# A change to a kernel

A Trainium2 kernel in raw Bass. Each change is traced through the code before it is run; then its result is given, and at the end why.

## The inputs

From the reference program:

~~~python
kernel_name = 'mk_gnn_resnorm_d4_gnn_r64_5759e9'
~~~

The reference program's inputs, by name, type and shape:

~~~text
x: float32 [100000, 32]
src: int32 [25000]
dst: int32 [25000]
edge_attr3_2x32: float32 [25000, 2, 32]
edge_attr_3: float32 [25000, 3]
edge_attr_32: float32 [25000, 32]
edge_weight: float32 [25000]
L0_gnn_w1: float32 [1, 64]
L0_gnn_b1: float32 [64]
L0_gnn_w2: float32 [64, 384]
L0_gnn_b2: float32 [384]
L2_gnn_W1: float32 [96, 64]
L2_gnn_b1: float32 [64]
L2_gnn_W2: float32 [64, 32]
L2_gnn_b2: float32 [32]
L3_gnn_W1: float32 [32, 32]
L3_gnn_b1: float32 [32]
L3_gnn_W2s: float32 [32, 64]
L3_gnn_b2s: float32 [64]
L3_gnn_W2d: float32 [32, 64]
L3_gnn_b2d: float32 [64]
L3_gnn_attn: float32 [1, 2, 32]
~~~

## The kernel

This version passes the check below. Parts that the changes do not touch are left out, as marked.

~~~python
from contextlib import ExitStack
from functools import partial
from math import pi, sqrt
import concourse.bass as bass
from concourse import mybir
N_NODES, FEAT = 100000, 32
N_EDGES = 25000
P = 128
T = -(-N_EDGES // P)
E_PAD = P * T
FULL = N_EDGES // T
EVEN = FULL // 16 * 16
# ... lines 13 to 15 left out
HI = -(-(N_NODES >> LOG_LO) // 16) * 16
# ... lines 17 to 26 left out
ENDS = 8
# ... lines 28 to 31 left out
FIRST_OUT = [12, 24]
TOP = -(-T // 8) * 8
SLOTS = 2
# ... lines 35 to 37 left out
GATHER_CHUNK = 28
CHUNKS = T // GATHER_CHUNK
SHORT_AFTER = 5
HIST_UNITS = GATHER_CHUNK // 2
HIST_SLOTS = HIST_UNITS // 2
QUADS = T // 4
EARLY = CHUNKS - 1
# ... lines 45 to 51 stand in the diff
D_CHUNKS = N_NODES // (P * D_ROWS)
D_TAIL = N_NODES - D_CHUNKS * P * D_ROWS
TAIL_P, TAIL_ROWS = D_TAIL // 4, 4
# ... lines 55 to 57 left out
D_UNITS = D_ROWS // UNIT_ROWS
# ... lines 59 to 69 left out
def gnn_kernel(nc, x, src, dst, r_feat, rel, edge_attr, edge_weight, w1, b1, w2, b2,
               m_w1, m_b1, m_w2, m_b2, g_w1, g_b1, g_w2s, g_b2s, g_w2d, g_b2d, attn, out):
    f32, i32, f16 = mybir.dt.float32, mybir.dt.int32, mybir.dt.float16
    ALU, ACT, AX = mybir.AluOpType, mybir.ActivationFunctionType, mybir.AxisListType.X
    with ExitStack() as ctx:
# ... lines 75 to 86 left out
        A_dst = sb("A_dst", [P, T, FEAT])
# ... lines 88 to 91 left out
        def edge_rows(words, width):
            return words[:, 0:T * width].rearrange("p (t f) -> p t f", f=width)
        msg_words = sb("A_msg", [P, T * (FEAT + 1) + 4])
        tmp_words = sb("A_tmp", [P, T * (FEAT + 1)])
        A_msg, msg_wide = edge_rows(msg_words, FEAT), edge_rows(msg_words, FEAT + 1)
# ... lines 97 to 142 left out
        idx_next = sb("idx_next", [P, T], i32)
# ... lines 144 to 186 left out
        src_rows = [sem(f"src_rows_{c}") for c in range(CHUNKS)]
        dst_rows = [sem(f"dst_rows_{c}") for c in range(CHUNKS)]
# ... lines 189 to 204 left out
        table_ready, table_stored = sem("table_ready"), sem("table_stored")
# ... lines 206 to 211 left out
        first_hop_ready, first_hop_out = sem("first_hop_ready"), sem("first_hop_out")
        sums2_in = [sem(f"sums2_in_{c}") for c in range(CHUNKS)]
        short_in = sem("short_in")
        acc_ready = sem("acc_ready")
        sums_in = [sem(f"sums_in_{c}") for c in range(CHUNKS)]
# ... lines 217 to 233 left out
        f_centered, f_squared, f_var, f_std = sem("f_centered"), sem("f_squared"), sem("f_var"), sem("f_std")
# ... lines 235 to 265 left out
        kept, run, before, run_end, spare = cv(P, T), cv(P, T), cv(P, T), cv(P, T), cv(P, TOP)
# ... lines 267 to 301 left out
        edge_no = small2[:, 0, :].bitcast(i32)
# ... lines 303 to 311 left out
        def bcast(ap, n):
            return ap.unsqueeze(len(ap.shape)).to_broadcast(list(ap.shape) + [n])
# ... lines 314 to 317 left out
        def pipeline(eng, *steps, after={}, loop=False, head=0):
            lag = len(steps) - 1
            def turn(i, parity):
                for k, step in enumerate(steps):
                    if step is None or isinstance(i, int) and not 0 <= i - k < QUADS:
# ... lines 323 to 325 left out
            while i < QUADS + lag:
                end = min([t for t in after if t >= i] + [QUADS - 1]) + 1
                pairs = (end - i) // 2
                if loop and i > lag + head and i % 2 == 0 and pairs > 1:
# ... lines 330 to 333 left out
                else:
                    turn(i, i % 2)
                    i += 1
# ... lines 337 to 349 stand in the diff
        def maxima_until(c):
            return weights_until(c) + ENDS if c >= 0 else 0
        assert maxima_until(EARLY - 1) < T
        HOOKS = dict(soft_max=12, exp_scores=13, weights=13, exp_rows=14, normalise=15, turn=16, take_turned=17, product=18,
                     take_product=19, sums=20, add=21, square=22, variance=23, root=24, scale=25)
        def in_time(hooks):
            after, late = {}, []
            last = QUADS + SLOTS - 1
            timed = [(CHUNK_QUADS * c + HOOKS[name], partial(part, c)) for name, part, chunks in hooks for c in chunks]
            for t, step in sorted(timed, key=lambda hook: hook[0]):
                if t <= last:
                    after.setdefault(t, []).append(step)
# ... lines 362 to 371 stand in the diff
                for step, lag, times in steps:
# ... lines 373 to 378 stand in the diff
                body(0, 0, 0, P, D_ROWS)
                body(1, 0, 1, P, D_ROWS)
                first = 1
            if last > first:
                with eng.Fori(first, last) as i:
                    body(i * 2, i, 0, P, D_ROWS)
                    body(i * 2 + 1, i, 1, P, D_ROWS)
            if tail:
                body(D_CHUNKS - 1, D_CHUNKS // 2, 0, P, D_ROWS)
                body(D_CHUNKS, D_CHUNKS // 2, 1, TAIL_P, TAIL_ROWS)
        def node_rows(ap, c, parts):
            if parts == P:
                return ap[bass.ds(c * (P * D_ROWS), P * D_ROWS), :].rearrange("(p r) f -> p r f", p=P)
            return ap[D_CHUNKS * P * D_ROWS:N_NODES, :].rearrange("(p r) f -> p r f", p=parts)
        def node_units(slot, n_rows):
            if n_rows == TAIL_ROWS:
                return [(0, slot, TAIL_ROWS)]
# ... lines 396 to 398 left out
        def _(sp):
# ... lines 400 to 417 left out
            sp.dma_start(wide[:, 0:T * FEAT], flat(A_dst[:])).then_inc(zeros_stored, 16)
            sp.dma_start(wide[:, T * FEAT:], A_dst[:, 0:T // FEAT + 1, :].rearrange("p t f -> p (t f)")[:, 0:T]).then_inc(zeros_stored, 16)
            for zeroed in (edge_sums, edge_sums2, tables[2]):
                sp.dma_start(zeroed.rearrange(main3, t=T), A_dst[:]).then_inc(zeros_stored, 16)
# ... lines 422 to 437 left out
            def x_parts(c):
                return (P, D_ROWS) if c < D_CHUNKS else (TAIL_P, TAIL_ROWS)
            def load_x(c):
                parts, n_rows = x_parts(c)
                if c >= X_SLOTS:
                    sp.wait_ge(x_copied, c - X_SLOTS + 1)
                sp.dma_start(x_in[0:parts, c % X_SLOTS, 0:n_rows, :], node_rows(x, c, parts)).then_inc(x_loaded[c % X_SLOTS], 16)
            def store_x(c):
                parts, n_rows = x_parts(c)
                sp.wait_ge(x_copied, c + 1)
                sp.dma_start(node_rows(x_pos, c, parts), x_out[0:parts, c % XP_SLOTS, 0:n_rows, :]
# ... lines 449 to 458 left out
            full_rows = D_CHUNKS * P * D_ROWS
            sp.dma_start(node_pos[:, 0:D_CHUNKS * D_ROWS].rearrange("p (c r) -> p c r", r=D_ROWS),
                         pos_table[0:full_rows, :].rearrange("(c p r) a -> p c (r a)", p=P, r=D_ROWS)).then_inc(node_pos_in, 16)
            sp.dma_start(node_pos[0:TAIL_P, D_CHUNKS * D_ROWS:D_CHUNKS * D_ROWS + TAIL_ROWS],
                         pos_table[full_rows:N_NODES, :].rearrange("(p r) a -> p (r a)", r=TAIL_ROWS)).then_inc(node_pos_in, 16)
            for c in range(D_CHUNKS + 1):
                store_x(c)
                if c + X_SLOTS <= D_CHUNKS:
# ... lines 467 to 473 stand in the diff
                sp.dma_start(n_x[0:parts, slot, 0:n_rows, :], node_rows(x, c, parts)).then_inc(n_loaded[slot], 16)
            sp.wait_ge(short_ready, 1)
            n = sp.value_load(n_short[0:1, 0:1], min_val=0, max_val=T)
            sp.wait_ge(gather_ok, 2)
            node_chunks(sp, load_nodes, 0, 1, False)
            exchange(0, tmp_wide)
            ahead = [1] + [last + 1 for _, last, _ in NODE_PAIRS[:2]] + [D_CHUNKS // 2]
            node_chunks(sp, load_nodes, ahead[0], ahead[1], False)
            sp.wait_ge(table_ready, parts_until(1))
# ... lines 483 to 487 left out
            node_chunks(sp, load_nodes, ahead[1], ahead[2], False)
            sp.wait_ge(table_ready, parts_until(2))
            with sp.If(n2 > FEW2):
                sp.dma_start(tables[2].rearrange(main3, t=T), A_msg).then_inc(table_stored, 16)
            with sp.Else():
                sp.dma_start(tables[2].rearrange(main3, t=T)[:, 0:FEW2, :], A_msg[:, FEW:FEW + FEW2, :]).then_inc(table_stored, 16)
            node_chunks(sp, load_nodes, ahead[2], ahead[3], True)
# ... lines 495 to 497 left out
            for c in range(CHUNKS):
                sp.dma_start(chunk(A_msg, c), chunk(edge_sums.rearrange(main3, t=T), c)).then_inc(sums_in[c], 16)
            sp.wait_ge(hop_done, 16 * FEWEST2 * 3)
            sp.wait_ge(short_in, 5)
            for c in range(CHUNKS):
                sp.dma_start(chunk(A_tmp, c), chunk(edge_sums2.rearrange(main3, t=T), c)).then_inc(sums2_in[c], 16)
            exchange(3, A_dst)
            for a, b in PIECES:
# ... lines 506 to 512 stand in the diff
                for a, b in PIECES:
                    sp.dma_start(rf[a:b, slot], edges[a * T:b * T, :].rearrange("(p t) f -> p t f", t=T)
# ... lines 515 to 518 left out
            assert REST % 4 == 0 and true_quads % 2 == 1 and QUADS % 2 == 1
# ... lines 520 to 524 left out
            for i in range((true_quads + 1) // 2, QUADS // 2):
                for slot in range(SLOTS):
                    load_rf(i * 2 + slot, slot, 0)
            load_rf(QUADS - 1, 0, 0)
            sp.wait_ge(scattered, 16 * T)
        @block.gpsimd
        def _(pool):
# ... lines 532 to 552 left out
            pool.affine_select(out=ident[:], in_=ident[:], compare_op=ALU.not_equal, fill=1.0, base=0,
# ... lines 554 to 597 left out
            for k in range(XP_SLOTS):
                pool.wait_ge(x_stored[k], 16 * len(range(k, D_CHUNKS + 1, XP_SLOTS)))
# ... lines 600 to 645 left out
            pool.wait_ge(table_stored, 16 * parts_until(0))
            pool.wait_ge(gather_ok, 2)
            short_columns(take_short(lambda t: msg_wide[:, t, :], tables[0], idx_short), few_done, range(FEWEST),
                          keep=lambda t: max(t - 24, 0) // 15)
            first_out = put_short(edge_sums, out_short, lambda t: A_sum[:, t, :])
            pool.wait_ge(first_hop_ready, 1)
            short_columns(first_out, first_hop_out, range(FIRST_OUT[0]))
            pool.wait_ge(table_stored, 16 * parts_until(1))
# ... lines 654 to 659 stand in the diff
            second_columns(take_short(lambda t: A_msg[:, t, :], tables[2], idx2))
            short_columns(first_out, first_hop_out, range(FIRST_OUT[1], FEWEST))
            pool.wait_ge(acc_ready, 1)
            second_columns(put_short(edge_sums2, out2, lambda t: A_tmp[:, t, :]))
            for k in (3, 4):
                pool.wait_ge(table_stored, 16 * parts_until(k))
                pool.wait_ge(gather_ok, k + 2)
                for q in range(QUADS):
# ... lines 668 to 676 left out
                    first = 4 * (quad_of(q) if k == 3 else q)
                    gather(lambda t: A_src[:, t, :], tables[k], pos_i, edge_limit, lambda t: here,
                           range(first, first + 4))
            for slot in range(SLOTS):
                pool.wait_ge(n_stored[slot], 16 * (D_CHUNKS // 2 + 1))
            for i, c in enumerate(LAST_ORDER):
                pool.wait_ge(final_ready, i + 1)
                for t in range(c * GATHER_CHUNK, (c + 1) * GATHER_CHUNK):
                    pool.indirect_dma_start(
                        out=out, out_offset=bass.IndirectOffsetOnAxis(ap=out_i[:, t:t + 1], axis=0),
                        in_=A_dst[:, t, :], in_offset=None, bounds_check=node_limit,
                        oob_is_err=False).then_inc(scattered, 16)
        @block.scalar
        def _(act):
            done = {"root": 0, "square": 0, "norm": 0}
            def next_root(scale, bias=None):
                done["root"] += 1
                act.wait_ge(var_ready, done["root"])
# ... lines 695 to 702 stand in the diff
                def take_root(i):
                    act.wait_ge(f_var, base + i + 1)
                    nc.scalar.activation(chunk(std, order[i]), chunk(stat, order[i]), ACT.Sqrt, scale=scale,
                                         bias=bias[:]).then_inc(f_std, 1)
                return square, take_root
            def norm(of, scale=1.0 / FEAT, bias=eps_t):
                in_turn(*norm_steps(of, scale=scale, bias=bias))
            def next_square(of):
                done["square"] += 1
                act.wait_ge(centered, done["square"])
# ... lines 713 to 715 left out
            for i in range(T // GATHER_CHUNK):
                for k in range(HIST_UNITS):
# ... lines 718 to 723 left out
                    nc.scalar.activation(lo_hot[:, 2 * slot + 1, :], far, ACT.Relu, scale=-1.0,
                                         bias=ones[:, 0:1]).then_inc(lo_ready, 1)
            def copy_x(c):
                parts, n_rows = (P, D_ROWS) if c < D_CHUNKS else (TAIL_P, TAIL_ROWS)
                to = x_out[0:parts, c % XP_SLOTS, 0:n_rows, :]
# ... lines 729 to 734 left out
                nc.scalar.copy(to[:, :, FEAT], node_pos[0:parts, c * D_ROWS:c * D_ROWS + n_rows])
                nc.scalar.copy(to[:, :, 0:FEAT], x_in[0:parts, c % X_SLOTS, 0:n_rows, :]).then_inc(x_copied, 1)
# ... lines 737 to 758 left out
            for u in range(T // 2):
# ... lines 760 to 763 left out
                nc.scalar.activation(hidT[:, u % PAIRS_DEEP, :], ew_all[:, q % EW_SLOTS, slot * 2 * P:(slot + 1) * 2 * P], ACT.Relu,
                                     bias=b1col[:], scale=w1col[:]).then_inc(hid_ready, 1)
# ... lines 766 to 770 left out
            norm(A_dst, ONE_VAR / FEAT, one_eps)
            act.wait_ge(gather_ok, 2)
            nc.scalar.copy(msg_wide[:, FEW:T, 0:FEAT], same[:, 0:1].unsqueeze(2).to_broadcast([P, T - FEW, FEAT])).then_inc(msg_cleared, 1)
# ... lines 774 to 776 left out
            def unit_sizes(c, j):
                return c % SLOTS, P if c < D_CHUNKS else TAIL_P, c * D_UNITS + j
            def bring_rows(c, j, s, nr):
                slot, parts, u = unit_sizes(c, j)
                width = (nr // 4) * parts
                act.wait_ge(n_turned, u + (1 + SLOTS * D_UNITS))
                act.wait_ge(n_mm, u + 1)
                nc.scalar.copy(n_xT[:, s, 0:width], banks[s][:, 0:width]).then_inc(n_xt, 1)
            def take_products(i, c, j, s, nr):
                slot, parts, u = unit_sizes(c, j)
                n, r = nr * FEAT, j * UNIT_ROWS
                act.wait_ge(n_mm, u + (1 + SLOTS))
                nc.scalar.activation(n_q[0:parts, slot, r:r + nr, :].rearrange("p r f -> p (r f)"),
                                     node_products(i, 0)[0:parts, 0:n], ACT.Square)
                if j == 0 and c >= SLOTS:
                    act.wait_ge(n_stored[slot], c // SLOTS * 16)
                nc.scalar.copy(n_o[0:parts, slot, r:r + nr, :].rearrange("p r f -> p (r f)"),
                               node_products(i, 1)[0:parts, 0:n]).then_inc(n_bank, 1)
            def node_norms(c):
                slot = c % SLOTS
                parts, n_rows = (P, D_ROWS) if c < D_CHUNKS else (TAIL_P, TAIL_ROWS)
                var, dev = n_s[0:parts, 4 * slot, 0:n_rows], n_s[0:parts, 4 * slot + 1, 0:n_rows]
                def node_root(k, scale, eps):
                    act.wait_ge(n_var, c * 2 + k)
                    nc.scalar.activation(dev, var, ACT.Sqrt, scale=scale, bias=eps[0:parts]).then_inc(n_std, 1)
                def node_square(half):
                    rows = slice(half * (n_rows // 2), (half + 1) * (n_rows // 2))
                    act.wait_ge(n_z, 2 * c + half + 1)
                    nc.scalar.activation(n_q[0:parts, slot, rows, :], n_o[0:parts, slot, rows, :],
                                         ACT.Square).then_inc(n_zsq, 1)
                def node_store():
                    node_root(2, 1.0 / FEAT, eps_t)
                    act.wait_ge(n_out, c + 1)
# ... lines 810 to 817 stand in the diff
                for i in range(len(units) + NODE_LAG):
                    if i < len(units):
                        bring_rows(*units[i])
                    if norms:
                        norms.pop(0)()
                    k = i - NODE_LAG
                    if k >= 0:
                        take_products(k, *units[k])
                        if k + 1 == len(units) or units[k + 1][0] != units[k][0]:
# ... lines 827 to 836 stand in the diff
            norm(A_dst)
            for slot in range(SLOTS):
                act.wait_ge(n_stored[slot], 16 * (D_CHUNKS // 2 + 1))
# ... lines 840 to 844 left out
                nc.scalar.copy(catT[:, slot, :], banks[slot][0:96, :]).then_inc(e_catT, 1)
            def hidden(q, slot):
                act.wait_ge(e_h, q + (1 + SLOTS))
# ... lines 848 to 866 stand in the diff
            act.wait_ge(table_stored, 16 * parts_until(4))
            def copy_turned3(q, slot):
                act.wait_ge(a_turned, q + (1 + SLOTS))
                act.wait_ge(a_mm, q + 1)
                nc.scalar.copy(catT3[:, slot, :], banks[slot][0:HF + 1, :]).then_inc(a_catT, 1)
            def slope(q, slot):
                act.wait_ge(a_mm, q + (1 + SLOTS))
                act.wait_ge(a_used, q + 1)
                nc.scalar.activation(leaky[:, slot], banks[2 + slot][:].rearrange("p (t g) -> p t g", t=4)
                                     [:, :, HF:2 * HF], ACT.Copy, scale=NEG_SLOPE).then_inc(a_act, 1)
                act.wait_ge(res_mm, q + (1 + SLOTS))
                nc.scalar.copy(A_dst[:, bass.ds(q * 4, 4), :], banks[4 + slot][:, 0:P].rearrange("p (t f) -> p t f", f=FEAT)
# ... lines 879 to 882 left out
            def exp_scores(c):
                act.wait_ge(exp_req, c + 1)
                at = slice(weights_until(c - 1), weights_until(c))
                nc.scalar.activation(pair_c[:, at, :], pair_c[:, at, :], ACT.Exp).then_inc(exp_done, 1)
            def exp_last_scores():
                act.wait_ge(exp_req, EARLY + 1)
                nc.scalar.activation(pair_c[:, 0:ENDS, :], pair_c[:, 0:ENDS, :], ACT.Exp)
                at = slice(weights_until(EARLY - 1), T)
# ... lines 891 to 894 left out
            def take_turned(width, n):
                act.wait_ge(msg_turned, n)
                if width > 512:
                    nc.scalar.copy(msgT[:, 512:width], banks[7][:, 0:width - 512])
                width = min(width, 512)
                nc.scalar.copy(msgT[:, 0:width], banks[6][:, 0:width]).then_inc(msg_T, 1)
            def take_product(columns, n):
                act.wait_ge(msg_mm, n)
                to = A_msg[:, columns, :].rearrange("p t f -> p (t f)")
                width = min(to.shape[1], 512)
                if to.shape[1] > 512:
                    nc.scalar.copy(to[:, 512:], banks[7][:, 0:to.shape[1] - 512])
                nc.scalar.copy(to[:, 0:width], banks[6][:, 0:width]).then_inc(msg_out, 1)
            def take_sums(c):
                act.wait_ge(msg_mm, c + 1)
                if c == 0:
                    act.wait_ge(run_ready, 1)
# ... lines 912 to 918 stand in the diff
            def columns_of(c):
                return slice(c * GATHER_CHUNK, (c + 1) * GATHER_CHUNK)
            first, early = slice(0, ENDS), range(EARLY)
            square, take_root = norm_steps(A_dst, A_msg, LAST_ORDER)
            n_long_reg = act.value_load(n_long[0:1, 0:1], min_val=0, max_val=E_PAD)
            with act.If(n_long_reg > ENDS):
# ... lines 925 to 939 left out
                in_turn(square, take_root)
            with act.Else():
                after, late = in_time([
# ... lines 943 to 945 left out
                    ("square", lambda c: square(c - 1), early[1:]), ("root", lambda c: take_root(c - 1), early[1:])])
                pipeline(act, None, copy_turned3, slope, after=after)
                for part in late:
                    part()
# ... lines 950 to 955 left out
                take_product(first, EARLY + 2)
                for i in (CHUNKS - 2, CHUNKS - 1):
                    square(i)
                    take_root(i)
# ... lines 960 to 962 left out
        def _(pe):
# ... lines 964 to 966 left out
            def seam(width):
                seams["n"] += 1
                pe.wait_ge(ends_ready, 3 + seams["n"])
                turn(banks[6][0:width, 0:P], end_col[:, 0:width], P).then_inc(ends_turned, 1)
                pe.wait_ge(carry_ready, seams["n"])
                turn(banks[7][:, 0:width], seam_shift[0:width, :], width).then_inc(carry_turned, 1)
            pe.wait_ge(consts_ready, 1)
            half = HI // 2
# ... lines 975 to 996 left out
            for h in range(2):
                of = node_count[:, h * half:(h + 1) * half]
                nc.tensor.matmul(banks[2 + h][:, 0:half], upto, of, start=True, stop=True)
                last = nc.tensor.matmul(banks[4 + h][:, 0:half], all_ones, of, start=True, stop=True)
# ... lines 1001 to 1031 left out
            turn(banks[6][0:1, 0:P], spare[:, 0:1], P).then_inc(count_turned, 1)
            for i in range(SHORT_AFTER * GATHER_CHUNK // 4, QUADS):
                radial_pair(i)
# ... lines 1035 to 1042 stand in the diff
                    slot, parts = c % SLOTS, P if c < D_CHUNKS else TAIL_P
                    if j == 0:
                        pe.wait_ge(n_loaded[slot], c // SLOTS * 16 + 16)
                    pe.wait_ge(n_xt, c * D_UNITS + (j + 1))
                    for k in range(nr // 4):
                        r = j * UNIT_ROWS + 4 * k
                        last = turn(banks[s][:, k * parts:(k + 1) * parts],
                                    n_x[0:parts, slot, r:r + 4, :].rearrange("p r f -> p (r f)"), parts)
                    last.then_inc(n_turned, 1)
                def products(i, c, j, s, nr):
                    parts, u = P if c < D_CHUNKS else TAIL_P, c * D_UNITS + j
                    pe.wait_ge(n_xt, u + (1 + SLOTS))
                    pe.wait_ge(n_bank, u + 1)
                    for k in range(nr // 4):
                        for w in range(2):
                            last = nc.tensor.matmul(node_products(i, w)[0:parts, k * P:(k + 1) * P],
                                                    n_xT[:, s, k * parts:(k + 1) * parts],
                                                    nodes_w[:, w * P:(w + 1) * P], start=True, stop=True)
                    last.then_inc(n_mm, 1)
                turn_rows(*units[0])
                for i, unit in enumerate(units):
                    if i + 1 < len(units):
                        turn_rows(*units[i + 1])
# ... lines 1066 to 1076 stand in the diff
            pe.sem_inc(e_turned, SLOTS)
            pe.sem_inc(e_h, SLOTS)
            pe.sem_inc(e_v, SLOTS)
# ... lines 1080 to 1097 left out
            pipeline(pe, turn_cat, first_product, second_product, after={SEAM_TURN: [lambda: seam(32)]})
# ... lines 1099 to 1138 left out
            after, late = in_time([("turn", lambda c: turn_messages(c * GATHER_CHUNK, CHUNK_QUADS, c + 1), early),
                                   ("product", lambda c: message_product(CHUNK_QUADS, c + 1), early)])
            pipeline(pe, turn_cat3, project, after=after)
            for part in [*after.get(QUADS + 1, ()), *late]:
                part()
# ... lines 1144 to 1155 left out
        def _(v):
            ends_reg = []
            count = {"norm": 0, "seq": 0, "root": 0, "square": 0, "ends": 0, "turned": 0, "carry": 0}
            def step(ins):
                count["seq"] += 1
                ins.then_inc(dve_seq, 1)
                v.wait_ge(dve_seq, count["seq"])
            def done(ins, s, n):
                ins.then_inc(s, 1)
                v.wait_ge(s, n)
            def tt(o, a, b, op):
                return v.tensor_tensor(out=o, in0=a, in1=b, op=op)
# ... lines 1168 to 1175 left out
            def root(ins):
                count["root"] += 1
                done(ins, var_ready, count["root"])
# ... lines 1179 to 1186 stand in the diff
                        make(c).then_inc(f_centered, 1)
                        return
                    step(make(c))
                    step(total(chunk(stat, c), chunk(a, c)))
                    step(ts(chunk(stat, c), chunk(stat, c), -1.0 / FEAT, ALU.mult))
                    tt(chunk(a, c), chunk(a, c), bcast(chunk(stat, c), FEAT), ALU.add).then_inc(f_centered, 1)
                def variance(i):
                    c = order[i]
                    v.wait_ge(f_squared, base + i + 1)
                    total(chunk(stat, c), chunk(squares, c)).then_inc(f_var, 1)
                def scale(i):
                    c = order[i]
                    v.wait_ge(f_std, base + i + 1)
                    step(v.reciprocal(chunk(std, c), chunk(std, c)))
                    finish(c, tt(chunk(a, c), chunk(a, c), bcast(chunk(std, c), FEAT), ALU.mult))
                return center, variance, scale
            def norm(a, make, finish, centered=False):
                in_turn(*norm_steps(a, make, finish, centered=centered))
            def seam(to, width, state_row, carry_row, mask, op0, op1, first, back=False, columns=None):
                e = 0 if back else to.shape[1] - 1
                count["ends"] += 1
                done(v.tensor_copy(end_col[:, 0:width], to[:, e, :]), ends_ready, count["ends"])
                v.wait_ge(ends_turned, count["ends"])
                w = slice(0, width)
                flip = slice(None, None, -1) if back else slice(None)
                step(v.tensor_tensor_scan(out=seam_state[w, flip], data0=rows[w, state_row, flip],
                                          data1=banks[6][w, 0:P][:, flip], initial=first, op0=op0, op1=op1))
                edge = P - 1 if back else 0
                step(v.memset(seam_shift[w, edge:edge + 1], first))
# ... lines 1216 to 1223 left out
                def add_carry(at):
                    for f in range(width):
# ... lines 1226 to 1259 left out
            v.memset(A_dst[:], 0.0).then_inc(gather_ok, 1)
# ... lines 1261 to 1481 left out
            for c in range(CHUNKS):
# ... lines 1483 to 1487 left out
                def n_rows(k):
# ... lines 1489 to 1526 left out
                v.tensor_copy(A_msg[:, cols, 0:8], path_sums[:, :, 0:8])
                step(tt(a4, n_first, bcast(path_sums[:, :, 8:16], 3), ALU.mult))
                step(tt(A_msg[:, cols, 8:32], path_sums[:, :, 16:40], vec_a, ALU.add))
                if c == SHORT_AFTER - 1:
                    make_short()
            sums(A_sum, A_msg)
            v.memset(msg_wide[:, 0:FEW, 0:FEAT], 0.0)
            step(v.memset(msg_wide[:, :, FEAT].bitcast(i32), SKIP))
            v.sem_inc(gather_ok, 1)
            v.wait_ge(pos_stored, 32)
            def first_table(c, ins):
                step(ins)
                v.tensor_copy(chunk(tmp_wide, c)[:, :, FEAT].bitcast(i32), chunk(short_row_i, c))
                tt(chunk(tmp_wide, c)[:, :, 0:FEAT], chunk(A_dst, c), bcast(chunk(dinv, c), FEAT), ALU.mult
                   ).then_inc(table_ready, 1)
            def add_layer0(c):
                v.wait_ge(dst_rows[c], 16 * GATHER_CHUNK)
                return tt(chunk(A_dst, c), chunk(A_dst, c), chunk(A_sum, c), ALU.add)
            norm(A_dst, add_layer0, first_table)
# ... lines 1546 to 1552 stand in the diff
                o, q = n_o[0:parts, slot, 0:n_rows, :], n_q[0:parts, slot, 0:n_rows, :]
                var, dev, r = s(0), s(1), s(2)
                def nroot(k, ins):
                    done(ins, n_var, c * 2 + k)
                    v.wait_ge(n_std, c * 2 + k)
                    nstep(v.reciprocal(r, dev))
                n_in = [0]
                def nstep(ins):
                    n_in[0] += 1
                    ins.then_inc(node_seq, 1)
                    v.wait_ge(node_seq, c * NODE_STEPS + n_in[0])
                halves = [slice(half * (n_rows // 2), (half + 1) * (n_rows // 2)) for half in range(2)]
                v.wait_ge(n_bank, c * D_UNITS + (n_unit + NODE_DEEP))
                nroot(1, total(var, q))
                nstep(tt(o, o, bcast(r, FEAT), ALU.mult))
                for rows in halves:
                    tt(o[:, rows, :], o[:, rows, :], mid(gb1c[0:parts], n_rows // 2), ALU.add).then_inc(n_z, 1)
                v.wait_ge(n_zsq, 2 * c + 1)
                total(var[:, halves[0]], q[:, halves[0], :])
                v.wait_ge(n_zsq, 2 * c + 2)
# ... lines 1573 to 1585 stand in the diff
                step(total(end_col[0:1, 1:2], banks[6][0:1, 0:P], ALU.max))
                v.sem_inc(seam_taken, 1)
            def second_list():
                step(v.tensor_copy(idx_f, idx_next[:, 0:FEW]))
# ... lines 1590 to 1606 left out
                ts(tmp_wide[:, 0:FEW, FEAT].bitcast(i32), row2, float(SKIP), ALU.add)
                take_count()
                for r in range(FEW2 // 8):
                    at = slice(8 * r, 8 * r + 8)
# ... lines 1611 to 1618 left out
                few = slice(0, FEW2)
# ... lines 1620 to 1638 left out
            def use_short_list():
# ... lines 1640 to 1645 left out
                ts(tmp_wide[:, :, FEAT].bitcast(i32), std[:], row_base[:], ALU.add, -1.0, ALU.add)
                step(v.memset(msg_wide[:], 0.0))
                v.memset(msg_wide[:, :, FEAT].bitcast(i32), SKIP).then_inc(gather_ok, 1)
                done(v.tensor_copy(stat[:], dinv2[:]), table_ready, parts_until(1))
            def use_second_list():
                few = slice(0, FEW2)
                v.tensor_copy(dinv2[:, few], std[:, few])
                v.tensor_copy(idx2[:, few], idx2_new)
                step(v.memset(msg_wide[:, few, :], 0.0))
                v.memset(msg_wide[:, few, FEAT].bitcast(i32), SKIP).then_inc(gather_ok, 1)
                done(v.tensor_copy(stat[:, few], dinv2[:, few]), table_ready, parts_until(1))
            def second_hop(width, to_table):
                acc, by = A_tmp[:, 0:width, :], bcast(dinv2[:, 0:width], FEAT)
                v.tensor_copy(idx2[:, 0:width], msg_wide[:, 0:width, FEAT].bitcast(i32))
                step(scan(acc, msg_wide[:, 0:width, 0:FEAT], same2, ALU.mult, ALU.add, 0.0))
                if width == FEW2:
                    v.memset(A_msg[:, 0:width, :], 0.0).then_inc(gather_ok, 1)
                seam(acc, FEAT, 0, 1, in_first2, ALU.mult, ALU.add, 0.0)
                v.sem_inc(seam_taken, 1)
                step(tt(acc, acc, by, ALU.mult))
                done(tt(to_table, acc, by, ALU.mult), table_ready, parts_until(2))
                if width == T:
                    v.wait_ge(table_stored, 16 * parts_until(2))
                    v.memset(A_msg[:, 0:width, :], 0.0).then_inc(gather_ok, 1)
            def third_hop(width):
                acc, msg, by = A_tmp[:, 0:width, :], A_msg[:, 0:width, :], bcast(dinv2[:, 0:width], FEAT)
                step(scan(msg, msg, same2, ALU.mult, ALU.add, 0.0))
                seam(msg, FEAT, 0, 1, in_first2, ALU.mult, ALU.add, 0.0)
# ... lines 1674 to 1680 stand in the diff
            before_it = dict(count)
            seq_after = count["seq"] + 100
            with v.If(n > FEW):
# ... lines 1684 to 1706 left out
            with v.Else():
                use_second_list()
                v.sem_inc(dve_seq, seq_after - count["seq"])
# ... lines 1710 to 1716 stand in the diff
                with v.If(n2 > FEW2):
                    hop(T)
# ... lines 1719 to 1725 stand in the diff
            v.wait_ge(first_hop_out, 16 * FEWEST)
            v.wait_ge(short_in, 4)
            tt(A_src[:], A_src[:], bcast(stat[:], FEAT), ALU.add).then_inc(centered, 1)
            for c in range(CHUNKS):
                v.wait_ge(sums_in[c], 16)
                last = stt(chunk(A_dst, c), chunk(A_msg, c), 0.25, chunk(A_dst, c), ALU.mult, ALU.add)
            step(last)
            v.wait_ge(squared, count["square"])
# ... lines 1734 to 1744 left out
            v.wait_ge(centered, count["square"])
            step(v.reciprocal(r3[:], std[:]))
            v.sem_inc(gather_ok, 1)
            def add_layer1(c):
                v.wait_ge(sums2_in[c], 16)
                return stt(chunk(A_dst, c), chunk(A_tmp, c), 0.25, chunk(A_dst, c), ALU.mult, ALU.add)
            norm(A_dst, add_layer1, lambda c, ins: ins.then_inc(table_ready, 1), centered=True)
            v.wait_ge(table_ready, parts_until(3))
            spread(A_sum, A_dst, A_msg)
            v.wait_ge(ea_in, 48)
            for slot in range(SLOTS):
                v.wait_ge(n_stored[slot], 16 * (D_CHUNKS // 2 + 1))
# ... lines 1757 to 1767 left out
            def take(turn, slot):
                q = quad_of(turn)
                starts = isinstance(turn, int) and turn in (0, END_QUADS)
# ... lines 1771 to 1783 left out
            def join_ends():
                last = slice(T - ENDS, T)
# ... lines 1786 to 1791 left out
                v.sem_inc(carry_ready, 1)
            v.wait_ge(table_stored, 16 * parts_until(3))
            def add_layer2(c):
# ... lines 1795 to 1801 stand in the diff
            with v.If(ends_reg[0] > ENDS):
                def pass_early():
                    pass_seam()
                    v.wait_ge(carry_turned, count["carry"])
# ... lines 1806 to 1812 stand in the diff
                after = {SEAM_TURN: [lambda: seam(*maxima_seam, columns=slice(0, ENDS))]}
                for c in range(CHUNKS - 1):
# ... lines 1815 to 1824 stand in the diff
            v.sem_inc(gather_ok, 1)
            v.wait_ge(table_ready, parts_until(4))
            spread(A_sum, A_dst, A_msg, count["carry"])
# ... lines 1828 to 1849 left out
            def forward(to, of, mask, lo, hi, op0, op1, first):
                for h in range(HEADS):
                    so_far = to[:, lo - 1, h:h + 1] if lo else first
# ... lines 1853 to 1864 left out
            def weigh(rows, by):
                tt(heads(rows), heads(rows), bcast(by, FEAT), ALU.mult).then_inc(w_ready, 1)
            def normalise(rows, columns, sums_to, n):
# ... lines 1868 to 1871 left out
                tt(A_msg[:, columns, :], rows[:, :, 0:FEAT], rows[:, :, FEAT:HF], ALU.add).then_inc(msg_ready, 1)
# ... lines 1873 to 1917 left out
            def last_weights():
                first_last = weights_until(EARLY - 1)
                v.wait_ge(a_used, QUADS + SLOTS)
# ... lines 1921 to 1938 left out
            first, early, by_chunk = slice(0, ENDS), range(EARLY), []
            center, variance, scale = norm_steps(
                A_dst, lambda c: tt(chunk(A_dst, c), chunk(A_dst, c), sums_rows if c in by_chunk else chunk(A_sum, c), ALU.add),
                lambda c, ins: ins.then_inc(final_ready, 1), A_msg, LAST_ORDER, centered=True)
# ... lines 1943 to 1945 left out
            with v.If(long_reg > ENDS):
                v.sem_inc(msg_ready, EARLY)
                pipeline(v, bring_both, None, score)
                v.wait_ge(a_used, QUADS + SLOTS)
# ... lines 1950 to 1980 left out
            with v.Else():
                after, late = in_time([
# ... lines 1983 to 2022 left out
~~~

## The check

Each version is built for the chip and then run in the instruction-level simulator with its race detector on. The run must end, and the outputs must be finite and agree with the reference within bounds. A version can fail by a data race, a semaphore race, a deadlock, NaN or inf, wrong values, a read of memory that it has not written, or a refusal by the build. The simulator fills memory that was never written with NaN and refuses most reads of bytes that still belong to an earlier tile. The race detector takes semaphore waits and drains, with what follows from them, as order. Queue order serves between TensorE's matmuls and transposes, except in the row-tile case below; on another engine it does not order a compute instruction's write after an earlier compute instruction's read, whatever the distance. It also counts as data races, when nothing orders them, two engines on one PSUM bank and 32-partition quadrant, reads included; two matmuls from different row tiles of one tiling mode into one bank and quadrant; and two Pool instructions in which different Q7 cores both read or both write the same 16 partitions, the cores being counted from each operand's start partition. A wait on an engine's compute instruction covers its earlier compute instructions. Most reads of SBUF or PSUM bytes last written under another tensor's name are refused, padding included.

## Change 1, to the kernel above

~~~diff
--- before.py
+++ after.py
@@ -45,7 +45,7 @@
 WINDOW = GATHER_CHUNK + 2 * ENDS
 CHUNK_QUADS = GATHER_CHUNK // 4
 MSG = GATHER_CHUNK * FEAT
-TABLE_PARTS = [CHUNKS, 1, 1, CHUNKS, CHUNKS]
+TABLE_PARTS = [CHUNKS, 1, 1, CHUNKS, CHUNKS + 1]
 def parts_until(k):
     return sum(TABLE_PARTS[:k + 1])
 D_ROWS = 60
@@ -337,13 +337,15 @@
                 for step in after.get(i - 1, ()):
                     step()
         def chunk(a, c):
-            return a[:, c * GATHER_CHUNK:(c + 1) * GATHER_CHUNK]
+            return a[:, c] if isinstance(c, slice) else a[:, c * GATHER_CHUNK:(c + 1) * GATHER_CHUNK]
         END_QUADS = ENDS // 4
         SEAM_TURN = 2 * END_QUADS + 2
         def quad_of(turn):
             if isinstance(turn, int) and turn < END_QUADS:
                 return QUADS - END_QUADS + turn
             return turn - END_QUADS
+        LAST_PIECE = T - ENDS - 4
+        LAST_PIECES = [*range(CHUNKS - 1), slice((CHUNKS - 1) * GATHER_CHUNK, LAST_PIECE), slice(LAST_PIECE, T)]
         LAST_ORDER = [*range(1, CHUNKS), 0]
         def weights_until(c):
             return (c + 1) * GATHER_CHUNK + ENDS if c >= 0 else 0
@@ -362,10 +364,10 @@
                 else:
                     late.append(step)
             return after, late
-        def in_turn(*steps):
-            for i in range(CHUNKS + len(steps) - 1):
+        def in_turn(*steps, parts=CHUNKS):
+            for i in range(parts + len(steps) - 1):
                 for k, step in enumerate(steps):
-                    if 0 <= i - k < CHUNKS:
+                    if 0 <= i - k < parts:
                         step(i - k)
         def staggered(*steps):
             for i in range(max(lag + times for _, lag, times in steps)):
@@ -373,6 +375,7 @@
                     if 0 <= i - lag < times:
                         step(i - lag)
         NODE_PAIRS = [(0, 3, False), (3, 4, False), (4, 5, False), (5, D_CHUNKS // 2, True)]
+        NODE_CHUNKS = [range(0, 5), range(5, 8), range(8, 10), range(10, D_CHUNKS + 1)]
         assert D_CHUNKS % 2 == 1 and D_UNITS % 2 == 1
         def node_chunks(eng, body, first, last, tail):
             if first == 0:
@@ -467,7 +470,7 @@
                     load_x(c + X_SLOTS)
             def exchange(k, of, order=range(CHUNKS)):
                 for i, c in enumerate(order):
-                    sp.wait_ge(table_ready, parts_until(k) - CHUNKS + i + 1)
+                    sp.wait_ge(table_ready, parts_until(k) - TABLE_PARTS[k] + i + 1)
                     sp.dma_start(chunk(tables[k].rearrange(main3, t=T), c), chunk(of, c)).then_inc(table_stored, 16)
             def load_nodes(c, half, slot, parts, n_rows):
                 sp.wait_ge(n_turned, c * D_UNITS + D_UNITS)
@@ -506,7 +509,7 @@
                 sp.dma_start(A_tmp[a:b], edge_attr[a * T:b * T, :].rearrange(main3, t=T)).then_inc(ea_in, 16)
             sp.dma_start(A_tmp[FULL:FULL + 1, 0:REST, :],
                          edge_attr[FULL * T:N_EDGES, :].rearrange("(p t) f -> p t f", p=1)).then_inc(ea_in, 16)
-            exchange(4, A_dst)
+            exchange(4, A_dst, LAST_PIECES)
             edges = r_feat.rearrange("e h f -> e (h f)")
             def load_rf(q, slot, rest_row):
                 sp.wait_ge(a_used, q + 1)
@@ -654,6 +657,7 @@
             pool.wait_ge(gather_ok, 3)
             n2 = pool.value_load(n_short2[0:1, 0:1], min_val=0, max_val=T)
             second_columns(take_short(lambda t: msg_wide[:, t, :], tables[1], idx2))
+            pool.wait_ge(first_hop_ready, 2)
             short_columns(first_out, first_hop_out, range(*FIRST_OUT))
             pool.wait_ge(table_stored, 16 * parts_until(2))
             pool.wait_ge(gather_ok, 4)
@@ -695,8 +699,8 @@
                 nc.scalar.activation(std[:], stat[:], ACT.Sqrt, scale=scale,
                                      bias=bias[:] if bias else 0.0).then_inc(std_ready, 1)
             def norm_steps(of, squares=A_sum, order=range(CHUNKS), scale=1.0 / FEAT, bias=eps_t):
-                base = done["norm"] * CHUNKS
-                done["norm"] += 1
+                base = done["norm"]
+                done["norm"] += len(order)
                 def square(i):
                     act.wait_ge(f_centered, base + i + 1)
                     nc.scalar.activation(chunk(squares, order[i]), chunk(of, order[i]), ACT.Square).then_inc(f_squared, 1)
@@ -810,8 +814,7 @@
                     act.dma_start(node_rows(out, c, parts), n_o[0:parts, slot, 0:n_rows, :]).then_inc(n_stored[slot], 16)
                 return [lambda: node_root(1, THREE_VAR / FEAT, three_eps), lambda: node_square(0), lambda: node_square(1),
                         node_store]
-            def nodes(first, last_pair, tail):
-                chunks = list(range(2 * first, 2 * last_pair)) + ([D_CHUNKS - 1, D_CHUNKS] if tail else [])
+            def nodes(chunks):
                 units = [(c, *unit) for c in chunks
                          for unit in node_units(c % SLOTS, D_ROWS if c < D_CHUNKS else TAIL_ROWS)]
                 norms = []
@@ -827,10 +830,10 @@
                             norms += node_norms(units[k][0])
                 for part in norms:
                     part()
-            nodes(*NODE_PAIRS[0])
+            nodes(NODE_CHUNKS[0])
             next_root(1.0)
-            for window in NODE_PAIRS[1:]:
-                nodes(*window)
+            for chunks in NODE_CHUNKS[1:]:
+                nodes(chunks)
             next_square(A_src)
             next_root(TWO_VAR / FEAT, two_eps)
             next_root(THREE_VAR / FEAT, three_eps)
@@ -848,19 +851,20 @@
                 act.wait_ge(e_v, q + 1)
                 nc.scalar.activation(hidT2[0:HID0, slot, :], banks[2 + slot][0:HID0, :], ACT.Relu,
                                      bias=mb1[:]).then_inc(e_hT, 1)
-            square, take_root = norm_steps(A_dst, A_msg)
+            square, take_root = norm_steps(A_dst, A_msg, LAST_PIECES)
             n_ends_reg = act.value_load(n_ends[0:1, 0:1], min_val=0, max_val=T)
             with act.If(n_ends_reg > ENDS):
                 pipeline(act, None, copy_turned, hidden, loop=True)
-                in_turn(square, take_root)
+                in_turn(square, take_root, parts=len(LAST_PIECES))
             with act.Else():
                 after = {}
                 for c in range(CHUNKS - 1):
                     after[7 * c + 12] = [lambda c=c: square(c)]
                     after[7 * c + 14] = [lambda c=c: take_root(c)]
                 pipeline(act, None, copy_turned, hidden, after=after)
-                square(CHUNKS - 1)
-                take_root(CHUNKS - 1)
+                for part in (square, take_root):
+                    part(CHUNKS - 1)
+                    part(CHUNKS)
             act.sem_inc(a_catT, SLOTS)
             act.sem_inc(a_act, SLOTS)
             act.sem_inc(res_used, SLOTS)
@@ -912,7 +916,7 @@
                 elif c == 1:
                     act.wait_ge(first_sums, 1)
                 else:
-                    act.wait_ge(f_centered, CHUNKS * (done["norm"] - 1) + c - 1)
+                    act.wait_ge(f_centered, done["norm"] - CHUNKS + c - 1)
                 nc.scalar.copy(run_same[:, :, 1:], mid(same[:, columns_of(c)], FEAT))
                 nc.scalar.copy(sums_rows[:, 16:], banks[7][:, 0:MSG - 512].rearrange("p (t f) -> p t f", f=FEAT))
                 nc.scalar.copy(sums_rows[:, 0:16], banks[6][:].rearrange("p (t f) -> p t f", f=FEAT)).then_inc(msg_out, 1)
@@ -1035,8 +1039,7 @@
             seam(32)
             pe.sem_inc(n_mm, SLOTS)
             pe.sem_inc(n_turned, SLOTS * D_UNITS)
-            def nodes(window, first, last_pair, tail):
-                chunks = list(range(2 * first, 2 * last_pair)) + ([D_CHUNKS - 1, D_CHUNKS] if tail else [])
+            def nodes(window, chunks):
                 units = [(c, *unit) for c in chunks
                          for unit in node_units(c % SLOTS, D_ROWS if c < D_CHUNKS else TAIL_ROWS)]
                 def turn_rows(c, j, s, nr):
@@ -1066,11 +1069,11 @@
                     if i == NODE_DEEP - 1 and window:
                         pe.wait_ge(seam_taken, window)
                     products(i, *unit)
-            for window, (first, last_pair, tail) in enumerate(NODE_PAIRS):
-                nodes(window, first, last_pair, tail)
-                if not tail:
+            for window, chunks in enumerate(NODE_CHUNKS):
+                nodes(window, chunks)
+                if window + 1 < len(NODE_CHUNKS):
                     seam(32)
-                if first == 0:
+                if window == 0:
                     pe.wait_ge(count_ready, 2)
                     turn(banks[6][0:1, 0:P], end_col[:, 0:1], P).then_inc(count_turned, 1)
             seam(32)
@@ -1179,8 +1182,8 @@
                 v.wait_ge(std_ready, count["root"])
                 step(v.reciprocal(std[:], std[:]))
             def norm_steps(a, make, finish, squares=A_sum, order=range(CHUNKS), centered=False):
-                base = count["norm"] * CHUNKS
-                count["norm"] += 1
+                base = count["norm"]
+                count["norm"] += len(order)
                 def center(i):
                     c = order[i]
                     if centered:
@@ -1546,7 +1549,9 @@
             v.wait_ge(table_ready, parts_until(0))
             root(ts(stat[:], dinv_short[:], 1.0, ALU.mult))
             step(v.tensor_copy(dinv_short[:], std[:]))
-            def nodes(c, half, slot, parts, n_rows):
+            def node_chunk(c):
+                slot = c % SLOTS
+                parts, n_rows = (P, D_ROWS) if c < D_CHUNKS else (TAIL_P, TAIL_ROWS)
                 n_unit = len(node_units(slot, n_rows))
                 def s(k):
                     return n_s[0:parts, 4 * slot + k, 0:n_rows]
@@ -1573,13 +1578,18 @@
                 nroot(2, total(var[:, halves[1]], q[:, halves[1], :]))
                 assert n_in[0] == NODE_STEPS
                 done(tt(o, o, bcast(r, FEAT), ALU.mult), n_out, c + 1)
+            def nodes(chunks):
+                for c in chunks:
+                    node_chunk(c)
             n = v.value_load(n_short[0:1, 0:1], min_val=0, max_val=T)
             def first_hop(width):
                 a_sum, by = A_sum[:, 0:width, :], bcast(dinv_short[:, 0:width], FEAT)
-                v.tensor_copy(idx_next[:], msg_wide[:, :, FEAT].bitcast(i32))
                 step(scan(a_sum, msg_wide[:, 0:width, 0:FEAT], same_short, ALU.mult, ALU.add, 0.0))
                 seam(a_sum, FEAT, 0, 1, in_first_short, ALU.mult, ALU.add, 0.0)
-                done(tt(a_sum, a_sum, by, ALU.mult), first_hop_ready, 1)
+                head, rest = slice(0, FIRST_OUT[0]), slice(FIRST_OUT[0], width)
+                done(tt(a_sum[:, head, :], a_sum[:, head, :], by[:, head, :], ALU.mult), first_hop_ready, 1)
+                step(v.tensor_copy(idx_next[:], msg_wide[:, :, FEAT].bitcast(i32)))
+                done(tt(a_sum[:, rest, :], a_sum[:, rest, :], by[:, rest, :], ALU.mult), first_hop_ready, 2)
                 tt(tmp_wide[:, 0:width, 0:FEAT], a_sum, by, ALU.mult)
             def take_count():
                 v.wait_ge(count_turned, 2)
@@ -1674,7 +1684,7 @@
                 v.sem_inc(seam_taken, 1)
                 step(tt(msg, msg, by, ALU.mult))
                 done(tt(acc, acc, msg, ALU.add), acc_ready, 1)
-            node_chunks(v, nodes, *NODE_PAIRS[0])
+            nodes(NODE_CHUNKS[0])
             v.wait_ge(few_done, 16 * FEWEST)
             v.wait_ge(short_in, 1)
             v.wait_ge(msg_cleared, 1)
@@ -1710,7 +1720,7 @@
             count["seq"] = seq_after
             for k, hop in ((1, lambda width: second_hop(width, A_msg[:] if width == T else A_msg[:, FEW:FEW + FEW2, :])),
                            (2, third_hop)):
-                node_chunks(v, nodes, *NODE_PAIRS[k])
+                nodes(NODE_CHUNKS[k])
                 v.wait_ge(hop_done, 16 * FEWEST2 * k)
                 v.wait_ge(short_in, k + 1)
                 before_it = dict(count)
@@ -1719,7 +1729,7 @@
                 count.update(before_it)
                 with v.Else():
                     hop(FEW2)
-            node_chunks(v, nodes, *NODE_PAIRS[3])
+            nodes(NODE_CHUNKS[3])
             step(total(stat[:], A_src[:]))
             step(ts(stat[:], stat[:], -1.0 / FEAT, ALU.mult))
             count["square"] += 1
@@ -1795,7 +1805,7 @@
                 step(tt(chunk(A_msg, c), chunk(A_sum, c), chunk(A_dst, c), ALU.max))
                 return tt(chunk(A_dst, c), chunk(A_dst, c), chunk(A_msg, c), ALU.add)
             center, variance, scale = norm_steps(A_dst, add_layer2, lambda c, ins: ins.then_inc(table_ready, 1),
-                                                 A_msg)
+                                                 A_msg, LAST_PIECES)
             maxima_seam = (A_sum, FEAT, 2, 3, in_first_pen, ALU.add, ALU.max, -BIG)
             before_it = dict(count)
             seq_after = count["seq"] + 64
@@ -1806,7 +1816,7 @@
                 pipeline(v, bring_rows, None, None, take, after={SEAM_TURN: [pass_early]}, loop=True, head=END_QUADS)
                 join_ends()
                 seam(*maxima_seam, columns=slice(0, T))
-                in_turn(center, variance, scale)
+                in_turn(center, variance, scale, parts=len(LAST_PIECES))
                 v.sem_inc(dve_seq, seq_after - count["seq"])
             count.update(before_it)
             with v.Else():
@@ -1815,10 +1825,13 @@
                     after[7 * c + 11] = [lambda c=c: center(c)]
                     after[7 * c + 13] = [lambda c=c: variance(c)]
                     after[7 * c + 14] = [lambda c=c: scale(c)]
+                after[QUADS + 1] = [lambda: center(CHUNKS - 1)]
                 pipeline(v, bring_rows, None, None, take, after=after)
                 join_ends()
-                for part in (center, variance, scale):
-                    part(CHUNKS - 1)
+                center(CHUNKS)
+                for i in (CHUNKS - 1, CHUNKS):
+                    variance(i)
+                    scale(i)
                 pass_seam()
                 v.sem_inc(dve_seq, seq_after - count["seq"])
             count["seq"] = seq_after
~~~

### Trace

1. The hunks in order.
   - `TABLE_PARTS[4]` goes from 7 to 8.
   - `chunk` takes a slice, and `LAST_PIECE`/`LAST_PIECES` are new.
   - `in_turn` gets `parts`.
   - `NODE_CHUNKS` is new.
   - `exchange` uses `TABLE_PARTS[k]`, and `exchange(4, ...)` walks the pieces.
   - Pool waits `first_hop_ready` 2 before output columns 12..23.
   - The norm bases on act and vector count order lengths. `take_sums` follows.
   - `nodes` on act, PE and vector takes explicit chunk lists.
   - `first_hop` splits its scaling and moves the `idx_next` copy.
   - The layer 2 norm runs in 8 pieces, with `center(CHUNKS - 1)` at turn `QUADS + 1`.

2. Constants. T = 196, CHUNKS = 7, QUADS = 49, D_CHUNKS = 13 and the tail chunk is 13. LAST_PIECE = 196 - 8 - 4 = 184. The pieces are chunks 0..5, columns 168..183 and columns 184..195, so 8 pieces cover all 196 columns once.

3. Table counts. `parts_until` gives 7, 8, 9, 16, 24. `exchange(0)` waits 1..7, `exchange(3)` waits 10..16, and `exchange(4)` waits 24 - 8 + i + 1 = 17..24. The eight `finish` calls raise `table_ready` to 24. Eight DMAs raise `table_stored` from 256 to 384 = 16 * 24, which is what pool and act wait for. Each DMA carries 16. The sums agree.

4. Norm bases. Every earlier norm has 7 parts, so `base` stays a multiple of 7 on both engines until layer 2. Layer 2 adds 8 on both sides. The last norm uses `LAST_ORDER` with 7 entries. `take_sums` then waits `done["norm"] - CHUNKS + c - 1`, which is the last norm's base plus c - 1, the same meaning as before. `norm_steps` is called outside the If/Else on vector, so `count.update(before_it)` does not lose the 8.

5. Is piece 6 complete when `center(6)` runs at turn 50? `pipeline(v, bring_rows, None, None, take, ...)` has lag 3, so i runs 0..51 and `after[50]` is executed. At i = 50, `take` handles turn 47. `quad_of(47)` = 45, columns 180..183. Quads 0..45 are then done, exactly up to column 184. For comparison, `center(0)` at 11 follows turn 8, quad 6, the last of chunk 0. Turn 48 (quad 46, columns 184..187) comes at i = 51, and `join_ends` acts on `slice(T - ENDS, T)` = 188..195. Both fall in the last piece, centred afterwards.

6. Can the later scan be disturbed by the early centre? `add_layer2` writes A_msg and A_dst in its own columns and only reads A_sum, so a running value at A_sum column 183 survives. Act's `square(6)` writes A_msg 168..183 after `f_centered`. The last read of A_msg by `make` was closed by `step(make(c))`. The body of `join_ends` is partly left out; it is not guessed at.

7. Does the Else branch hang? Act, after its pipeline: square(6), square(7), root(6), root(7). Vector: center(6), center(7), variance(6), scale(6), variance(7), scale(7).
   - square(7) needs f_centered base+8, given before variance(6).
   - root(6) needs f_var base+7, given before scale(6) waits.
   - root(7) needs base+8, given by variance(7), which needs square(7).
   
   No cycle. The If branch runs both sides through `in_turn(..., parts=8)`, with each square following its centre.

8. The `seq_after = count["seq"] + 64` budget. Each piece steps `make`, the inner max, total, ts and reciprocal: 5. Eight pieces give 40 where seven gave 35. The seams and `join_ends` add steps in lines left out; that leaves 24 for them. The printed seam shows two steps plus a few unseen. `take` in the unrolled pipeline of 49 turns could hardly use steps even before. It likely fits, but the unseen part keeps some doubt. The 100 budget in the first hop grows by one step.

9. Node windows. Lists are 0..4, 5..7, 8..9, 10..13, each chunk once, equal on all three engines. D_UNITS is odd and the counters go by `c * D_UNITS + j`, so a window ending at chunk 4 keeps the turn slot parity. `node_products(i, ...)` restarts at i = 0 in a window. Could its bank still hold an untaken product? Between windows PE runs `seam(32)`, which waits `ends_ready`. Vector gives that only after `v.wait_ge(n_bank, ...)` and `n_out` of the window's last chunk, so act has emptied all product banks, 6 and 7 too. The new window then waits `seam_taken` at `NODE_DEEP - 1`. The PSUM page's bank and quadrant rule is kept.

10. SP still loads with `ahead` = [1, 4, 5, 6]: chunks 2..7 before table 1 is stored. `load_nodes(7)` waits `n_turned` 8 * D_UNITS. With the initial 2 * D_UNITS this means chunks 0..5 turned, and chunk 5 is now in window 1. Is that a cycle?
    - PE turning chunk 5 needs load 5 (chunks 0..3 turned), the first hop's seam, `count_ready` 2, `seam_taken` 1 and act's copies.
    - Act needs `next_root(1.0)`, whose `var_ready` feeds the second list's scale and so precedes table 1.
    - None of these needs table 1 stored, on the printed lines. Vector reaches `hop_done` only after window 1.
    
    Next, loads 8 and 9 need chunks up to 7 turned, all in window 1, before `second_hop(T)` waits `table_stored`. Loads 10 and 11 need chunks 8 and 9, window 2. No hang.

11. `first_hop`. The first `done` covers columns 0..11 and pool's DMAs read A_sum columns 0..11 after value 1. Vector then writes only 12..width, disjoint bytes. Pool's `first_hop_ready` 2 wait precedes `range(*FIRST_OUT)` = 12..23 and, by queue position, the later 24.. columns. The increment comes before window 1 on vector, so pool's wait is met. Both branches increment twice, with one run at run time. The tmp_wide product follows both `done`s.

12. The `idx_next` copy moved after the seam. The scan and seam write A_sum, not msg_wide, so column FEAT is intact. The copy is closed by `step` before `second_list` reads `idx_next` and before any memset of msg_wide. Its dtype and memory are the same as before.

13. Weighing. The riskiest new access is `center(CHUNKS - 1)` at turn 50 on columns 168..183, closed by `quad_of` with lag 3. The second is pool's read of A_sum columns 0..11 beside vector's writes, closed by the slices. Remaining doubt lies in the 64-step budget and in unseen waits in the first hop. The forecast is a pass; if it fails, a hang would be the likeliest form.

Verdict before the run: it passes the check (chance of passing: 82 in 100).

### Result

The version passed the check. It also gave the right result on a Trainium2 chip.

## Why change 1 passed

A near version deadlocked:

~~~text
DeadlockException: Deadlock detected!
simulate(): machine quiescent with 21 timeline(s) still parked — deadlock:
  core 0 I-14263: parked on SemWait { wait: SyncWait { sync_type: semaphore, id: 161, ant_name: Some("table_ready"), wait_mode: sem_ge_imm, wait_value: Some(24), wait_reg: None }, receive_overhead_ns: 7 }
  core 0 I-2446: parked on SemWait { wait: SyncWait { sync_type: semaphore, id: 162, ant_name: Some("table_stored"), wait_mode: sem_ge_imm, wait_value: Some(384), wait_reg: None }, receive_overhead_ns: 8 }
[cut]
~~~

From that version to this one:

~~~diff
--- before.py
+++ after.py
@@ -863,7 +863,7 @@
                     after[7 * c + 14] = [lambda c=c: take_root(c)]
                 pipeline(act, None, copy_turned, hidden, after=after)
-                for i in (CHUNKS - 1, CHUNKS):
-                    square(i)
-                    take_root(i)
+                for part in (square, take_root):
+                    part(CHUNKS - 1)
+                    part(CHUNKS)
             act.sem_inc(a_catT, SLOTS)
             act.sem_inc(a_act, SLOTS)
@@ -1826,10 +1826,11 @@
                     after[7 * c + 13] = [lambda c=c: variance(c)]
                     after[7 * c + 14] = [lambda c=c: scale(c)]
-                after[QUADS] = [lambda: center(CHUNKS - 1)]
-                after[QUADS + 1] = [lambda: variance(CHUNKS - 1), lambda: scale(CHUNKS - 1)]
+                after[QUADS + 1] = [lambda: center(CHUNKS - 1)]
                 pipeline(v, bring_rows, None, None, take, after=after)
                 join_ends()
-                for part in (center, variance, scale):
-                    part(CHUNKS)
+                center(CHUNKS)
+                for i in (CHUNKS - 1, CHUNKS):
+                    variance(i)
+                    scale(i)
                 pass_seam()
                 v.sem_inc(dve_seq, seq_after - count["seq"])
~~~

The easiest place to break is the vector engine's `after` table in the Else branch. Its loop over `range(CHUNKS - 1)` fills the keys `7 * c + 11`, `+ 13` and `+ 14`. For c = 5 these are 46, 48 and 49, and QUADS is 49. This version adds the piece 168..183 with `after[QUADS + 1] = [lambda: center(CHUNKS - 1)]`. Key 50 is free, so `scale(5)` at 49 survives.

The near version assigned `after[QUADS]`, a plain dict assignment that replaced the list holding `scale(5)`. Seven finishes then raised `table_ready` from 16 to 23 only. The message shows a wait for 24, and one for `table_stored` 384. Seven stores give 256 + 112 = 368. Which engines own the two ids is not printed; SP's last `exchange` wait and the vector engine's `v.wait_ge(table_ready, parts_until(4))` both wait for 24, and pool and act both wait for `table_stored` 384. The rule comes from the code and agrees with the message: each of the eight pieces must finish once.

Turn 50 is also the first correct turn for this centre. With lag 3, `take` has then handled turn 47, which is quad 45, columns 180..183. At turn 49 it had reached only quad 44, so the near version would also centre columns 180..183 too early (not run to a value).

The regrouped tail agrees on both engines: both centres precede `variance(CHUNKS - 1)`, and both squares precede the roots. The old order on the scalar engine would likely also have fitted (not run).

The trace in hindsight. Steps 3, 5 and 7 decided it: eight finishes reach 24, the piece is complete at turn 50, and the tails on the two engines have no cycle. The trace never compared key `QUADS + 1` with the loop's keys 46, 48 and 49, so the loss of a step by overwriting, the near version's fault, was not looked for; step 3 took "the eight `finish` calls" as given. Step 8 rested on left-out steps within the 64 budget, and step 6 on the partly hidden `join_ends`. The pass settles both doubts for the branch that ran, and the chip run gave the right result too.

To carry over. When a change assigns a new entry in a dict of hooks that a loop has filled, compute the loop's last keys and check that the new key is free; then count that every piece's finishing step still runs once.
